# A change to a kernel

A Trainium2 kernel in raw Bass. Each change is traced through the code before it is run; then its result is given, and at the end why.

## The inputs

From the reference program:

~~~python
kernel_name = 'mk_prb_d1_jaxref_r4_5f4b47'
~~~

The reference program's inputs, by name, type and shape:

~~~text
L0_attn_x: float32 [4, 512, 512]
L0_attn_W_in: float32 [512, 512]
L0_attn_W_out: float32 [512, 512]
L0_attn_decay: float32 [512]
L0_attn_bias: float32 [512]
L0_ffn_wg_router: float32 [32, 512]
L0_ffn_w_gate: float32 [32, 512, 352]
L0_ffn_w_up: float32 [32, 512, 352]
L0_ffn_w_down: float32 [32, 352, 512]
L0_ffn_ws_gate: float32 [512, 704]
L0_ffn_ws_up: float32 [512, 704]
L0_ffn_ws_down: float32 [704, 512]
~~~

## The kernel

This version passes the check below. Parts that the changes do not touch are left out, as marked.

~~~python
from contextlib import ExitStack
import concourse.bass as bass
from concourse import mybir
F32 = mybir.dt.float32
F32R = mybir.dt.float32r
F16 = mybir.dt.float16
I16 = mybir.dt.int16
I32 = mybir.dt.int32
ALU = mybir.AluOpType
ACT = mybir.ActivationFunctionType
AX = mybir.AxisListType.X
P = 128
B, S, D = 4, 512, 512
# ... lines 14 to 17 left out
E, F, TOPK = 32, 352, 6
# ... lines 19 to 21 left out
FS_EVEN = FC * P
FS_ODD = 2 * F - FS_EVEN
FULL = (FC - 1) * P
WIDE = P // 2
NARROW = FLAST - WIDE
W_UP = DC * FULL
W_WIDE = 2 * W_UP
W_DOWN = W_WIDE + DC * P
# ... lines 30 to 33 left out
GU = DC * F
WW = 2 * GU + FC * D
PIECES = ((0, GU), (GU, 2 * GU), (2 * GU, WW))
# ... lines 37 to 41 left out
NB_BIG, NB_SMALL = 4, 3
HALF = P // 2
SQ = 32
QUARTERS = P // SQ
MAINB = HEAVY * NB_BIG + (E - HEAVY) * NB_SMALL
# ... lines 47 to 50 left out
ROW = D + E
SCORES = E + 2
BITS = 9
SH = 2 * B - 1
CLOSE = SH + E
UNITS = CLOSE + 1
BATCH = (B - 1,) + tuple(range(B - 1))
TURNED = B - 1
def rank_of(u):
    return u - SH
def shared(u):
    return u < SH or u == CLOSE
def x_half(u):
    return u // 2 % 2 if u < SH else rank_of(u) % 2
def tokens(u):
    return S if shared(u) else SLOTS[rank_of(u)]
def blocks(u):
    return TPB if shared(u) else NB_BIG if rank_of(u) < HEAVY else NB_SMALL
def block_rows(u, t):
    return min(P, tokens(u) - t * P)
def blocks_before(u):
    return sum(blocks(i) for i in range(SH, u))
def gather_rows(u, t):
    return -(-block_rows(u, t) // SQ) * SQ
def weights_ready(u):
    return rank_of(u) + 1 + min(rank_of(u) + 1, HEAVY)
def ends_half(u):
    return not shared(u) and blocks(u) == NB_BIG
def column(u, t):
    return blocks_before(u) + t
def shared_tile(t):
    return TPB * BATCH[t // TPB] + t % TPB
def weight_set(u):
    return u % 2 if u < SH else 2 + rank_of(u)
# ... lines 85 to 102 left out
def gate_done(q):
    return q + 1 - min(B - 1, (q + 1) // 6) - (q > 3 * CLOSE + 1)
# ... lines 105 to 108 left out
def down_loads(n):
    return 2 * raw_loads(n) + (n >= 1 and raw_half(n) == 0) + (n == weight_set(CLOSE))
def xring_loads(t, first):
    return first + t // 4
def build(nc, x, w_in, w_out, decay, bias, wg, w_gate, w_up, w_down, ws_gate, ws_up, ws_down, out,
          xn_rows, table):
    with ExitStack() as ctx:
# ... lines 116 to 161 left out
        xn_all = sb("xnT", [P, 2 * DC * S + 2 * NB_BIG * ROW])
        xnT = xn_all[:, 0:B * DC * S].rearrange("p (b c s) -> p b c s", b=B, c=DC)
# ... lines 164 to 202 left out
        rank_eid = sb("rank_eid", [P, E], I32)
        cnt_i = sb("cnt_i", [P, 4], I32)
        ids = sb("ids", [P, COLS], I32)
        wts = sb("wts", [P, MAINB])
# ... lines 207 to 209 left out
        xe = xn_all[:, 2 * DC * S:2 * DC * S + 2 * NB_BIG * ROW].rearrange("p (t r) -> p t r", r=ROW)
# ... lines 211 to 219 left out
        rows_at = bass.IndirectOffsetOnAxis
# ... lines 221 to 272 left out
        s_wu = sem("unit_weights_ready")
        s_wup = sem("end_weights_ready")
        s_pos = sem("positions_ready")
        s_order = sem("expert_order_ready")
# ... lines 277 to 293 left out
        s_gat = [[sem(f"gathered{i}_{t}") for t in range(4)] for i in range(2)]
# ... lines 295 to 326 left out
        XB_ALL = blocks_before(CLOSE)
        XT_ALL = TURNED + blocks_before(UNITS)
        SPLIT_ALL = splits_before(weight_set(CLOSE)) + len(pieces(CLOSE))
        def shared_down(s):
            lo = (2 * DC * FS_EVEN, 2 * GU)[s]
            return raw_all[:, lo:lo + FC * D]
# ... lines 333 to 375 left out
        def act_y(u, t):
            return (NB_BIG - 1) * rank_of(u) + t + 1
        def quarters(queue, u, which=range(QUARTERS)):
            par, last = x_half(u), blocks(u) - 1
            for t in range(blocks(u)):
                queue.wait_ge(s_gat[par][t], 16 * (rank_of(u) // 2 + 1))
            for a_ in which:
                for b in range(QUARTERS):
                    n = blocks(u) if b * SQ < block_rows(u, last) else last
                    queue.dma_start(xq[par][a_ * SQ:(a_ + 1) * SQ, 0:n, b, :],
                                    xe[b * SQ:(b + 1) * SQ, 4 * par:4 * par + n, a_ * P:(a_ + 1) * P]
                                    ).then_inc(s_xq[par], 16)
        @block.sync
        def _(sp):
            def load_tile(slot, src):
                sp.dma_start(xring[:, slot, :], src).then_inc(s_x[slot], 16)
            def tile_rows(dram, t):
                return dram[bass.ds(P * t, P), :]
            def load_set(h, before, g_src, u_src, d_src):
                for j, src in ((0, g_src), (1, u_src)):
                    if before is not None:
                        sp.wait_ge(s_w, gate_up_split(before))
                    lo, hi = PIECES[j]
                    sp.dma_start(raw[:, h, lo:hi].rearrange("p (c f) -> p c f", c=DC), src
# ... lines 400 to 402 left out
                lo, hi = PIECES[2]
                full = (FC - 1) * P
                sp.dma_start(raw[:, h, lo:hi - D].rearrange("p (c d) -> p c d", d=D),
                             d_src(0, full).rearrange("(c p) d -> p c d", p=P)).then_inc(s_ld[2][h], 16)
                sp.dma_start(raw[0:FLAST, h, hi - D:hi], d_src(full, F)).then_inc(s_ld[2][h], 16)
            def shared_set(s, before=None):
# ... lines 409 to 421 left out
                for at_ in range(0, P, f - FULL):
                    sp.dma_start(down[at_:at_ + f - FULL, FC - 1, :], ws_down[a + FULL:a + f, :]
# ... lines 424 to 429 left out
            def rank_set(r, before):
                e = sp.value_load(rank_eid[0:1, r:r + 1], min_val=0, max_val=E - 1)
# ... lines 432 to 483 left out
            sp.wait_ge(s_order, 1)
# ... lines 485 to 508 left out
            quarters(sp, CLOSE - 1)
            shared_set(1, CLOSE - 2)
# ... lines 511 to 513 left out
            sp.wait_ge(s_xt, TURNED + blocks_before(CLOSE - 1))
# ... lines 515 to 519 left out
            for t in range(TPB):
                sp.dma_start(xe[:, t, 0:D], tile_rows(x, last0 + t)).then_inc(s_xc, 16)
            more = sp.value_load(cnt_i[0:1, 0:1], min_val=0, max_val=XMAX)
# ... lines 523 to 528 left out
            with sp.If(more > 0):
                with sp.Fori(0, more) as k:
                    sp.wait_ge(s_w, SPLITS * k + SPLIT_ALL)
                    e = sp.value_load(eid[0:1, bass.ds(k, 1)], min_val=0, max_val=E - 1)
# ... lines 533 to 535 left out
        def _(pool):
# ... lines 537 to 544 left out
            pool.wait_ge(s_pool0, 2)
            def io(ap, pattern, base, mult):
                g.iota(ap, pattern=pattern, base=base, channel_multiplier=mult,
                       allow_small_or_imprecise_dtypes=True).then_inc(s_const, 1)
            io(iota_e[:], [[1, E]], 0, 0)
            io(blk128[:], [[P, XMAX]], 0, 0)
            io(here128[:], [[0, 1]], 0, P)
            io(first128[:, 0:HEAVY], [[NB_BIG * P, HEAVY]], 0, 0)
            io(first128[:, HEAVY:E], [[NB_SMALL * P, E - HEAVY]], HEAVY * NB_BIG * P, 0)
            io(no_token[:, 0:S], [[1, S]], T, 0)
            io(no_token[:, S:SEG], [[1, P]], T, 0)
            g.memset(one[:], 1.0).then_inc(s_const, 1)
            g.memset(ones[:], 1.0).then_inc(s_const, 1)
            g.memset(earlier[:], 1.0).then_inc(s_const, 1)
            g.memset(same_e[:], 0.0).then_inc(s_const, 1)
            g.memset(of_rank[:], 1.0).then_inc(s_const, 1)
            g.memset(scores[:, :, E:SCORES], -1.0).then_inc(s_const, 1)
            consts = 13
            def mark(ap, compare, fill, base, mult, step):
                nonlocal consts
                pool.wait_ge(s_const, consts)
                g.affine_select(out=ap, in_=ap, compare_op=compare, fill=fill, base=base,
                                pattern=[[step, ap.shape[1]]], channel_multiplier=mult
                                ).then_inc(s_const, 1)
                consts += 1
            mark(earlier[:], ALU.is_gt, 0.0, 0, -1, E)
            for b in range(B):
                mark(same_e[:], ALU.not_equal, 1.0, -E * b, 1, -1)
            for lo, nb, q0 in ((0, NB_BIG, 0), (HEAVY, NB_SMALL, HEAVY * NB_BIG)):
                ranks_of = of_rank[:, lo:lo + HEAVY]
                mark(ranks_of, ALU.is_gt, 0.0, 1 - q0, 1, -nb)
                mark(ranks_of, ALU.is_gt, 0.0, q0 + nb, -1, nb)
            pool.wait_ge(s_const, consts)
            g.tensor_tensor(by_e[:], same_e[:], iota_e[:], ALU.mult).then_inc(s_const, 1)
            pool.wait_ge(s_nat[1], 16)
            for dst in (xn_rows, out):
                w = dst.shape[1]
                pool.dma_start(dst[T:ROWS, :].rearrange("(a p) d -> p a d", p=P),
                               zrow[:, 0:w].unsqueeze(1).to_broadcast([P, 4, w])).then_inc(s_zero, 16)
            pool.dma_start(table.rearrange("(p s) one -> p (s one)", p=P), zrow).then_inc(s_zero, 16)
            pool.wait_ge(s_wd, 1)
            for j in range(TPB):
                pool.dma_start(xn_rows[0:T, D:ROW].rearrange("(b j p) e -> j p b e", b=B, j=TPB)[j],
                               wd[:].rearrange("p (j b e) -> p j b e", j=TPB, b=B)[:, j]
                               ).then_inc(s_wst, 16)
            pool.wait_ge(s_seg, 1)
            pool.wait_ge(s_zero, 48)
            for b in range(B):
                if b > 0:
                    pool.wait_ge(s_segst, 16 * b)
                at_ = slice(E * b, E * (b + 1))
                pool.indirect_dma_start(
                    out=table[:, :], in_=seg[at_, :], in_offset=None,
                    out_offset=rows_at(ap=seg_at[0:E, b:b + 1], axis=0)).then_inc(s_segst, 16)
            pool.wait_ge(s_segst, 16 * B)
            pool.dma_start(table.rearrange("(e s) one -> e (s one)", e=E)[:, CAP:CAP + P], seg[0:E, S:SEG]
                           ).then_inc(s_segst, 16)
            pool.wait_ge(s_segst, 16 * (B + 1))
            pool.wait_ge(s_row, 2)
            for i, n in ((0, MAINB), (1, XMAX)):
                pool.indirect_dma_start(
                    out=tabrow[0:n, i, :], out_offset=None, in_=table[:, :],
                    in_offset=rows_at(ap=row_at[0:n, i:i + 1], axis=0)).then_inc(s_tabl, 16)
            def gather(u):
                for t in range(blocks(u)):
                    n, col = gather_rows(u, t), column(u, t)
                    pool.indirect_dma_start(
                        out=xe[0:n, 4 * x_half(u) + t, :], out_offset=None, in_=xn_rows[:, :],
                        in_offset=bass.IndirectOffsetOnAxis(ap=ids[0:n, col:col + 1], axis=0),
                        bounds_check=ROWS - 1).then_inc(s_gat[x_half(u)][t], 16)
            def scatter(u):
                if u > SH:
                    pool.wait_ge(s_scat, 16 * blocks_before(u))
                for t in range(blocks(u)):
                    n, col = block_rows(u, t), column(u, t)
                    if t < NB_BIG - 1:
                        pool.wait_ge(s_ya, act_y(u, t))
                    else:
                        pool.wait_ge(s_yv, rank_of(u) + 1)
                    pool.indirect_dma_start(
# ... lines 625 to 639 stand in the diff
            for i in range(4):
                pool.wait_ge(s_xns[i], 16 * TILES // 4)
            pool.wait_ge(s_xt, TURNED)
# ... lines 643 to 652 stand in the diff
                        pool.wait_ge(s_sst[i], 16 * TPB)
                if u > SH:
                    scatter(u - 1)
            scatter(CLOSE - 1)
            def wait(semaphore, value):
                pool.wait_ge(semaphore, value)
                pool.sem_inc(s_turn, 1)
            more = pool.value_load(cnt_i[0:1, 0:1], min_val=0, max_val=XMAX)
            with pool.If(more > 0):
                pool.wait_ge(s_scat, 16 * XB_ALL)
                pool.wait_ge(s_fst, 16 * TPB)
                with pool.Fori(0, more) as k:
                    col = k + MAINB
                    g.tensor_copy(gidx[:], ids[:, bass.ds(col, 1)]).then_inc(s_gi, 1)
                    g.tensor_copy(sidx[:], ids[:, bass.ds(col, 1)]).then_inc(s_gi, 1)
                    wait(s_gi, 3 * k + 2)
                    wait(s_xt, k + XT_ALL)
                    pool.indirect_dma_start(
                        out=xe[:, 0, :], out_offset=None, in_=xn_rows[:, :],
                        in_offset=bass.IndirectOffsetOnAxis(ap=gidx[:], axis=0),
                        bounds_check=ROWS - 1).then_inc(s_xg, 16)
                    wait(s_xg, 16 * k + 16)
                    e = pool.value_load(eid[0:1, bass.ds(k, 1)], min_val=0, max_val=E - 1)
                    g.tensor_copy(swt[:], xe[:, 0, bass.ds(e + D, 1)]).then_inc(s_gi, 1)
                    g.tensor_copy(xe[:, 1, 0:D].rearrange("p (a i s) -> p a s i", a=QUARTERS, s=DC),
                                  xe[:, 0, 0:D].rearrange("p (a s i) -> p a s i", a=QUARTERS, s=DC)
                                  ).then_inc(s_xgn, 1)
                    wait(s_ya, k + (NB_BIG - 1) * E + 1)
                    pool.indirect_dma_start(
                        out=out[:, :], in_=y_sb[0], in_offset=None,
                        out_offset=bass.IndirectOffsetOnAxis(ap=sidx[:], axis=0),
                        bounds_check=ROWS - 1, compute_op=ALU.add).then_inc(s_scat, 16)
                    wait(s_scat, 16 * k + 16 * (XB_ALL + 1))
        @block.scalar
        def _(act):
            a = nc.scalar
            act.dma_start(wgT[:].rearrange("p c e -> p (c e)"), wg).then_inc(s_wgl, 16)
            act.dma_start(dec[:, 0, :], decay.rearrange("(p m) -> p m", m=DC)).then_inc(s_decl, 16)
            def copy(dst, src, scale=1.0):
                return a.activation(dst, src, ACT.Copy, scale=scale)
            def w_hi_piece(u, j):
                n = weight_set(u)
                half = raw_half(n)
                if j == DOWN:
                    act.wait_ge(s_ld[2][half], 16 * down_loads(n))
                else:
                    act.wait_ge(s_ld[min(j, UP)][half], 16 * raw_loads(n))
                if u >= SH:
                    act.wait_ge(s_dd if j == DOWN else s_ud,
                                3 * u if u == SH and j == NARROW_GU else 3 * (u - 1))
                copy(to_split(w_hi, u, j), from_raw(u, j)).then_inc(s_wh, 1)
            def deviation(t):
                act.wait_ge(s_var, t // 2 + 1)
                a.activation(std[:, t:t + 2], mv[:, t:t + 2, 1], ACT.Sqrt, bias=epst[:]
                             ).then_inc(s_std, 1)
            def normalise(t):
                act.wait_ge(s_norm, t // 2 + 1)
                if t >= 4:
                    act.wait_ge(s_byq, t - 3)
                    act.wait_ge(s_xnt, t - 3)
                a.activation(rows[:, t % 4, :], x_tile(t),
                             ACT.Identity, scale=rstd[:, t:t + 1], bias=nmr[:, t:t + 1]
                             ).then_inc(s_xn, 1)
            def reorder(t):
                act.wait_ge(s_xn, t + 1)
                if t >= 4:
                    act.wait_ge(s_xns[t % 4], 16 * (t // 4))
                copy(by_quarter[:, t % 4, :].rearrange("p (a s i) -> p a s i", a=QUARTERS, s=DC),
                     rows[:, t % 4, :].rearrange("p (a i s) -> p a s i", a=QUARTERS, s=DC)
                     ).then_inc(s_byq, 1)
            def xg_hi(i):
                if i == 1:
                    act.wait_ge(s_st, DC * B)
                else:
                    act.wait_ge(s_ud, 6 * (i - 1))
                copy(xT_hi[i % 2][:], xnT[:, BATCH[i]]).then_inc(s_xth, 1)
            def silu(q):
                u = q // 3
                if wide_only(u) and q % 3 == FC - 1:
                    act.wait_ge(s_ud, q + 1)
# ... lines 733 to 743 left out
            def silu_narrow(u):
                act.wait_ge(s_f, rank_of(u) + 1)
                n = tokens(u)
                a.activation(sg[P - NARROW:P, 0:n], h_sb[WIDE:FLAST, 0:n], ACT.Silu).then_inc(s_sgf, 1)
            def h_hi(q):
                act.wait_ge(s_h, q + 1)
                if q % 3 == 2 and not shared(q // 3):
                    act.wait_ge(s_he, rank_of(q // 3) + 1)
                n, k = tokens(q // 3), kf(q)
                if ends_half(q // 3):
                    full = (NB_BIG - 1) * P
# ... lines 755 to 885 left out
            def xt_hi(u, t):
# ... lines 887 to 889 left out
                copy(xT_hi[x_half(u)][:, :, t * P:t * P + n],
                     xT_raw[x_half(u)][:, :, t * P:t * P + n]).then_inc(s_xth, 1)
            def y_out(u, t):
                n, col = block_rows(u, t), column(u, t)
                act.wait_ge(s_yd, y_done(u, t))
                act.wait_ge(s_wu, weights_ready(u))
# ... lines 896 to 899 left out
                copy(y_sb[t][0:n, :], p_y[t][0:n, :], scale=wts[0:n, col:col + 1]).then_inc(s_ya, 1)
            def y_low(u):
                t = NB_BIG - 1
                n, col = block_rows(u, t), column(u, t)
                act.wait_ge(s_yd, y_done(u, t))
                act.wait_ge(s_wup, rank_of(u) + 1)
# ... lines 906 to 909 left out
                copy(y_sb[t][0:n, :], p_y[t][HALF:HALF + n, :], scale=wts[HALF:HALF + n, col:col + 1]
                     ).then_inc(s_ylo, 1)
            for u in range(UNITS):
                nxt = u + 1 if SH <= u + 1 < UNITS else None
                split = 1 if u == 0 else nxt
                early = nxt if u >= SH else None
                if u == SH - 1:
# ... lines 917 to 925 left out
                    for t in range(blocks(SH)):
# ... lines 927 to 932 left out
                if u == CLOSE:
                    for t in range(NB_SMALL):
# ... lines 935 to 953 left out
                if early is not None:
                    xt_hi(early, 0)
# ... lines 956 to 960 left out
                if early is not None:
                    xt_hi(early, 1)
                if u > SH:
                    if ends_half(u - 1):
# ... lines 965 to 971 left out
                if early is not None:
                    xt_hi(early, 2)
# ... lines 974 to 978 left out
                if early is not None and blocks(early) > 3:
                    xt_hi(early, 3)
# ... lines 981 to 985 left out
            more = act.value_load(cnt_i[0:1, 0:1], min_val=0, max_val=XMAX)
            with act.If(more > 0):
                with act.Fori(0, more) as k:
                    for j in (0, 1):
                        act.wait_ge(s_ld[j][0], 16 * (k + raw_loads(weight_set(CLOSE)) + 1))
                    act.wait_ge(s_ld[2][0], 32 * k + 16 * (down_loads(weight_set(CLOSE)) + 2))
# ... lines 992 to 1019 left out
        def _(pe):
# ... lines 1021 to 1115 left out
            def gate_up_pass(s, j, c, kc):
                lo = j * W_UP + kc * FULL + c * P
                return [w[:, s, lo:lo + P] for w in (w_hi, w_lo)]
            def wide_pass(s, kc):
                lo = W_WIDE + kc * P
                return [w[:, s, lo:lo + P] for w in (w_hi, w_lo)]
# ... lines 1122 to 1152 left out
            def gate_up(u, c, halves=(GATE, UP)):
# ... lines 1154 to 1159 left out
                for j in halves:
# ... lines 1161 to 1165 left out
                    elif j == 0 and c == 1 and u > SH:
                        pe.wait_ge(s_f, rank_of(u))
                    elif j == 0 and c == 1 and u > 0 and full_last(u - 1):
                        pe.wait_ge(s_h, q - 1)
                    elif j == 1 and c == 0 and u > SH:
                        pe.wait_ge(s_he, rank_of(u))
# ... lines 1172 to 1179 left out
            def x_of(u):
                return xT_hi[x_half(u)], xT_lo[x_half(u)]
            def down(u, c, tiles=None):
# ... lines 1183 to 1186 left out
                if ends_half(u):
# ... lines 1188 to 1191 left out
                lo = W_DOWN + c * D
                for t in tiles or range(blocks(u)):
                    if first:
                        y_free(u, t)
                    if ends_half(u) and t == NB_BIG - 1:
                        t_.matmul(p_y[t][:], hT_end[0:k, q % 2, :], w_hi[0:k, u % 2, lo:lo + D],
                                  start=first, stop=False)
                        mm = t_.matmul(p_y[t][:], hT_end[0:k, q % 2, :], w_lo[0:k, u % 2, lo:lo + D],
                                       start=False, stop=last)
                    elif wide_only(u) and last:
                        t_.matmul(p_y[t][:], hT_hi[:, q % 2, t * P:(t + 1) * P],
                                  w_hi[:, u % 2, lo:lo + D], start=False, stop=False)
                        mm = t_.matmul(p_y[t][:], hT_hi[:, q % 2, t * P:(t + 1) * P],
                                       w_lo[:, u % 2, lo:lo + D], start=False, stop=True)
                    else:
                        mm = three(p_y[t][:],
                                   [v[0:k, q % 2, t * P:(t + 1) * P] for v in (hT_hi, hT_lo)],
                                   [w[0:k, u % 2, lo:lo + D] for w in (w_hi, w_lo)], first, last)
                    if last:
                        mm.then_inc(s_yd, 1)
                if tiles and tiles[-1] < blocks(u) - 1:
# ... lines 1213 to 1217 left out
            def y_free(u, t):
# ... lines 1219 to 1225 left out
                elif t < NB_BIG - 1:
                    pe.wait_ge(s_ya, act_y(u - 1, t))
                else:
                    pe.wait_ge(s_yv, min(rank_of(u), HEAVY))
# ... lines 1230 to 1234 left out
            for u in range(CLOSE):
# ... lines 1236 to 1246 left out
            gate_up(CLOSE, 0, (GATE,))
            down(CLOSE - 1, 2)
            gate_up(CLOSE, 0, (UP,))
            gate_up(CLOSE, 1)
            down(CLOSE, 0)
            gate_up(CLOSE, 2)
            down(CLOSE, 1, range(TPB - 1))
            down(CLOSE, 2, range(TPB - 1))
            down(CLOSE, 1, (TPB - 1,))
            down(CLOSE, 2, (TPB - 1,))
            pe.wait_ge(s_route, 1)
            more = pe.value_load(cnt_i[0:1, 0:1], min_val=0, max_val=XMAX)
            with pe.If(more > 0):
                with pe.Fori(0, more) as k:
                    pe.wait_ge(s_xgn, k + 1)
                    pe.wait_ge(s_xt, k + XT_ALL)
                    for c in range(DC):
                        last = t_.transpose(p_tx[:, c * P:(c + 1) * P], xe[:, 1, c:D:DC], ident[:])
# ... lines 1265 to 1267 left out
                    for c in range(FC):
# ... lines 1269 to 1286 left out
                        if c == 0:
                            pe.wait_ge(s_ya, k + (NB_BIG - 1) * E)
                            pe.wait_ge(s_fin, TPB)
                        lo = W_DOWN + c * D
                        mm = three(p_y[0][:], [v[0:kk, c % 2, 0:P] for v in (hT_hi, hT_lo)],
                                   [w[0:kk, 0, lo:lo + D] for w in (w_hi, w_lo)],
# ... lines 1293 to 1298 left out
        def _(dve):
# ... lines 1300 to 1305 left out
            def low(dst, src, hi):
                return v.tensor_tensor(dst, src, hi, ALU.subtract)
# ... lines 1308 to 1345 left out
            def over_e(ap):
                return ap.unsqueeze(2).to_broadcast([P, TILES, E])
            def down_rows(ap):
                return ap.unsqueeze(1).to_broadcast([P, E, E])
            def along_rows(ap):
                return ap.unsqueeze(2).to_broadcast([P, E, E])
# ... lines 1352 to 1426 left out
            def expert_order():
                for lo in (0, E // 2):
                    rs = slice(lo, lo + E // 2)
                    by_rank = rc.rearrange("p (r e) -> p r e", e=E)
                    link(v.tensor_tensor(by_rank, rank.unsqueeze(1).to_broadcast([P, E // 2, E]),
                                         iota_e[:, rs].unsqueeze(2).to_broadcast([P, E // 2, E]),
                                         ALU.is_equal))
                    link(v.tensor_tensor(by_rank, by_rank,
                                         iota_e[:].unsqueeze(1).to_broadcast([P, E // 2, E]), ALU.mult))
                    link(v.tensor_reduce(tmp[:, rs], by_rank, AX, ALU.add))
                v.tensor_copy(rank_eid[:], tmp).then_inc(s_order, 1)
# ... lines 1438 to 1469 left out
            def extra_experts(k0):
                w = TE // E
                link(v.tensor_tensor(ie(rc), xend.unsqueeze(1).to_broadcast([P, w, E]),
                                     blk128[:, k0:k0 + w].unsqueeze(2).to_broadcast([P, w, E]),
# ... lines 1474 to 1493 left out
            def narrow_sum(u):
                n, p = tokens(u), p_gu[(2 * (3 * u + FC - 1) + 1) % 3]
                dve.wait_ge(s_nl, rank_of(u) + 1)
                v.tensor_tensor(h_sb[WIDE:P, 0:n], p[0:WIDE, 0:n], h_sb[WIDE:P, 0:n], ALU.add
                                ).then_inc(s_f, 1)
            def narrow_h(u):
                n = tokens(u)
                dve.wait_ge(s_sgf, rank_of(u) + 1)
                v.tensor_tensor(h_sb[WIDE:FLAST, 0:n], sg[P - NARROW:P, 0:n], h_sb[P - NARROW:P, 0:n],
                                ALU.mult).then_inc(s_h, 1)
            def h_lo(q):
                dve.wait_ge(s_hth, q + 1)
                n, k = tokens(q // 3), kf(q)
                if ends_half(q // 3):
                    full = (NB_BIG - 1) * P
# ... lines 1509 to 1511 left out
                    low(hT_end[0:k, q % 2, HALF:HALF + n - full], h_sb[0:k, full:n],
# ... lines 1513 to 1595 left out
            st_lo(1)
            scan_of(2, 0)
            scan_of(2, 1)
            dense_weights()
            scan_of(2, 2)
            w_lo_piece(0, GATE)
            w_lo_piece(0, UP)
            scan_of(2, 3)
            places()
            constants()
            st_lo(2)
            scan_of(3, 0)
            shift(0)
            scan_of(3, 1)
            load_order()
            scan_of(3, 2)
            main_slots()
            scan_of(3, 3)
            extra_slots()
            shift(1)
            shift(2)
            st_lo(3)
            w_lo_piece(0, WIDE_GU)
            w_lo_piece(0, NARROW_GU)
            mult(0)
            h_lo(0)
            w_lo_piece(0, DOWN)
            expert_order()
            dve.wait_ge(s_biasl, 16)
            def squares(u, t):
                n = gather_rows(u, t)
                if t == 0:
                    dve.wait_ge(s_ud, 3 * (u - 1))
                    if u == CLOSE:
                        dve.wait_ge(s_xqc, 16 * QUARTERS)
                    else:
                        dve.wait_ge(s_xq[x_half(u)], 16 * QUARTERS * QUARTERS * (rank_of(u) // 2 + 1))
                v.transpose(
                    xT_raw[x_half(u)][:, :, t * P:t * P + n].rearrange("p s (b j) -> p b s j", j=SQ),
                    xq[x_half(u)][:, t, 0:n // SQ, :].rearrange("p b (s i) -> p b s i", s=DC)
                ).then_inc(s_sq, 1)
            def xt_lo(u, t):
                i = blocks_before(u) + t
                n = block_rows(u, t)
                at_ = slice(t * P, t * P + n)
                dve.wait_ge(s_xth, TURNED + i + 1)
                low(xT_lo[x_half(u)][:, :, at_], xT_raw[x_half(u)][:, :, at_],
                    xT_hi[x_half(u)][:, :, at_]).then_inc(s_xt, 1)
            def y_half(u):
                t = NB_BIG - 1
                n, col = block_rows(u, t), column(u, t)
                dve.wait_ge(s_ylo, rank_of(u) + 1)
                v.scalar_tensor_tensor(out=y_sb[t][0:n, :], in0=p_y[t][0:n, :],
                                       scalar=wts[0:n, col:col + 1], in1=y_sb[t][0:n, :],
                                       op0=ALU.mult, op1=ALU.add).then_inc(s_yv, 1)
            def shared_bias(t):
                dve.wait_ge(s_xres[t % 4], 16 * (t // 4 + 1))
                link(v.tensor_tensor(y_sb[t % 4], y_sb[t % 4], bias_b[:], ALU.add))
                dve.wait_ge(s_x[t % 4], 16 * (TILES // 4 + t // 4))
                v.tensor_tensor(xring[:, t % 4, :], xring[:, t % 4, :], y_sb[t % 4], ALU.add
                                ).then_inc(s_xbias, 1)
            def shared_out(t):
                if t < TILES - TPB:
                    dve.wait_ge(s_xbias, t + 1)
                else:
                    dve.wait_ge(s_x[t % 4], 16 * (TILES // 4 + t // 4))
                dve.wait_ge(s_yd, t + 1)
                v.tensor_tensor(xring[:, t % 4, :], p_y[t % 4][:], xring[:, t % 4, :], ALU.add
                                ).then_inc(s_ysh, 1)
            def closing_bias(t):
                dve.wait_ge(s_xc, 16 * TPB)
                link(v.tensor_tensor(xe[:, t, 0:D], xe[:, t, 0:D], bias_b[:], ALU.add))
            def closing_x(t):
                dve.wait_ge(s_x[t], 16 * (TILES // 4 + B))
                link(v.tensor_tensor(xring[:, t, :], xring[:, t, :], xe[:, t, 0:D], ALU.add))
            def closing_out(t):
                dve.wait_ge(s_yd, y_done(CLOSE, t))
                v.tensor_tensor(xring[:, t, :], p_y[t][:], xring[:, t, :], ALU.add).then_inc(s_fin, 1)
            def table_out():
                dve.wait_ge(s_tabt, 1)
# ... lines 1676 to 1686 stand in the diff
                2: (lambda: shift(7), lambda: shift(8), segments),
                3: (main_rows, extra_rows, lambda: extra_experts(0), lambda: extra_experts(TILES)),
                4: (lambda: extra_experts(2 * TILES), lambda: extra_experts(3 * TILES), extra_blocks),
            }
            for u in range(UNITS):
                nxt = u + 1 if SH <= u + 1 < UNITS else None
                split = 1 if u == 0 else nxt
                early = nxt if u >= SH else None
                if u == SH - 1:
                    w_lo_piece(SH, GATE)
                    w_lo_piece(SH, UP)
                    mult(3 * u)
                    h_lo(3 * u)
                    w_lo_piece(SH, WIDE_GU)
                    for t in range(TPB * (u // 2 - 1), TPB * (u // 2)):
                        shared_out(t)
                    mult(3 * u + 1)
                    h_lo(3 * u + 1)
                    w_lo_piece(SH, DOWN)
                    for t in range(blocks(SH)):
                        squares(SH, t)
                        if t > 0:
                            xt_lo(SH, t - 1)
                    xt_lo(SH, blocks(SH) - 1)
# ... lines 1711 to 1716 stand in the diff
                    h_lo(3 * u)
                    for t in range(TPB):
                        closing_bias(t)
                    mult(3 * u + 1)
                    h_lo(3 * u + 1)
                    closing_x(0)
                    closing_x(1)
                    wide_h(u)
                    h_lo(3 * u + 2)
                    closing_x(2)
                    closing_x(3)
                    for t in range(TPB):
                        closing_out(t)
                    continue
                if u > 0:
                    mult(3 * u)
                if u == SH - 2:
                    table_out()
                if u < SH and u % 2 == 1:
                    for t in range(TPB * (u // 2), TPB * (u // 2 + 1)):
                        shared_bias(t)
                if early is not None:
                    squares(early, 0)
                if u > 0:
                    h_lo(3 * u)
                if split is not None:
# ... lines 1743 to 1748 stand in the diff
                if early is not None:
                    xt_lo(early, 1)
                if u > SH and ends_half(u - 1):
                    y_half(u - 1)
                if 2 <= u <= SH and (u % 2 == 0 or u == SH):
                    for t in range(TPB * ((u + 1) // 2 - 1), TPB * ((u + 1) // 2)):
                        shared_out(t)
                if u < SH - 1 and u % 2 == 0:
                    xg_lo(u // 2 + 1)
                if early is not None:
                    squares(early, 2)
                mult(3 * u + 1)
                if early is not None:
                    xt_lo(early, 2)
                h_lo(3 * u + 1)
                if early is not None and blocks(early) > 3:
                    squares(early, 3)
                if split is not None:
                    w_lo_piece(split, WIDE_GU)
                    if not wide_only(split):
                        w_lo_piece(split, NARROW_GU)
                if early is not None and blocks(early) > 3:
                    xt_lo(early, 3)
                for step in routing.get(u, ()):
                    step()
                if full_last(u):
                    mult(3 * u + 2)
                else:
                    wide_h(u)
                if split is not None:
                    w_lo_piece(split, DOWN)
                if u >= SH:
# ... lines 1781 to 1788 stand in the diff
                    for j in range(SPLITS):
                        dve.wait_ge(s_wh, SPLITS * k + SPLIT_ALL + j + 1)
                        low(split_part(w_lo, 0, j), raw_part(0, j), split_part(w_hi, 0, j)
                            ).then_inc(s_w, 1)
                    dve.wait_ge(s_xth, k + XT_ALL + 1)
                    low(xT_lo[0][:, :, 0:P], p_tx[:].rearrange("p (c t) -> p c t", c=DC),
                        xT_hi[0][:, :, 0:P]).then_inc(s_xt, 1)
                    for c in range(FC):
                        qk = 3 * k + 3 * UNITS + c
                        kk = kf(3 * SH + c)
                        dve.wait_ge(s_sg, qk + 1)
                        dve.wait_ge(s_ud, qk + 1)
                        dve.wait_ge(s_ht, qk)
                        p_g, p_u = p_gu[2 * c % 3], p_gu[(2 * c + 1) % 3]
                        if c < FC - 1:
                            v.tensor_tensor(h_sb[:, 0:P], sg[:, 0:P], p_u[:, 0:P], ALU.mult
                                            ).then_inc(s_h, 1)
                        else:
                            v.tensor_tensor(h_sb[0:WIDE, 0:P], sg[0:WIDE, 0:P], p_g[WIDE:P, 0:P],
                                            ALU.mult).then_inc(s_he, 1)
                            dve.wait_ge(s_nl, k + E + 1)
                            v.tensor_tensor(h_sb[WIDE:P, 0:P], p_u[0:WIDE, 0:P], h_sb[WIDE:P, 0:P],
                                            ALU.add).then_inc(s_f, 1)
                            dve.wait_ge(s_sgf, k + E + 1)
                            v.tensor_tensor(h_sb[WIDE:FLAST, 0:P], sg[P - NARROW:P, 0:P],
                                            h_sb[P - NARROW:P, 0:P], ALU.mult).then_inc(s_h, 1)
                        dve.wait_ge(s_hth, qk + 1)
                        low(hT_lo[0:kk, c % 2, 0:P], h_sb[0:kk, 0:P], hT_hi[0:kk, c % 2, 0:P]
                            ).then_inc(s_ht, 1)
_INS = ("x", "W_in", "W_out", "decay", "bias")
_NAMES = ["L0_attn_" + n for n in _INS] + ["L0_ffn_" + n for n in
                                           ("wg_router", "w_gate", "w_up", "w_down", "ws_gate",
                                            "ws_up", "ws_down")]
def kernel(**inputs):
    import numpy as np
    import concourse.bacc as bacc
    from concourse.bass_utils import run_bass_kernel_spmd
    nc = bacc.Bacc("TRN2", target_bir_lowering=False, num_devices=1)
    arrays, args = {}, []
    for name in _NAMES:
        a = np.ascontiguousarray(inputs[name])
        if name == "L0_attn_x":
            a = a.reshape(T, D)
        elif name.endswith("W_in"):
            a = np.ascontiguousarray(a.reshape(P, DC, P, DC).transpose(2, 3, 1, 0)).reshape(P, DC * D)
        elif name.endswith("W_out"):
            a = np.ascontiguousarray(a.T).reshape(P, DC * D)
        elif name.endswith("wg_router"):
            a = np.ascontiguousarray(a.T).reshape(P, DC * E)
        arrays[name] = a
        args.append(nc.dram_tensor(name, a.shape, mybir.dt.from_np(a.dtype), kind="ExternalInput").ap())
    out = nc.dram_tensor("out", (ROWS, D), F32, kind="ExternalOutput").ap()
    xn_rows = nc.dram_tensor("xn_rows", (ROWS, ROW), F32, kind="Internal").ap()
    table = nc.dram_tensor("slot_table", (E * PITCH, 1), F32, kind="Internal").ap()
    build(nc, *args, out, xn_rows, table)
    r = run_bass_kernel_spmd(nc, [arrays], core_ids=[0])
    return r.results[0]["out"][0:T].reshape(B, S, D)
~~~

## The check

Each version is built for the chip and then run in the instruction-level simulator with its race detector on. The run must end, and the outputs must be finite and agree with the reference within bounds. A version can fail by a data race, a semaphore race, a deadlock, NaN or inf, wrong values, a read of memory that it has not written, or a refusal by the build. The simulator fills memory that was never written with NaN and refuses most reads of bytes that still belong to an earlier tile.

## Change 1, to the kernel above

~~~diff
--- before.py
+++ after.py
@@ -625,15 +625,6 @@
                         out=out[:, :], in_=y_sb[t][0:n, :], in_offset=None,
                         out_offset=bass.IndirectOffsetOnAxis(ap=ids[0:n, col:col + 1], axis=0),
                         bounds_check=ROWS - 1, compute_op=ALU.add).then_inc(s_scat, 16)
-            def weights(u):
-                e = pool.value_load(rank_eid[0:1, rank_of(u):rank_of(u) + 1], min_val=0, max_val=E - 1)
-                for t in range(blocks(u)):
-                    pool.wait_ge(s_gat[x_half(u)][t], 16 * (rank_of(u) // 2 + 1))
-                for lo, hi in ((0, NB_SMALL), (NB_SMALL, blocks(u))):
-                    if lo < hi:
-                        n, col, at_ = gather_rows(u, hi - 1), column(u, lo), 4 * x_half(u)
-                        g.tensor_copy(wts[0:n, col:col + hi - lo].unsqueeze(2),
-                                      xe[0:n, at_ + lo:at_ + hi, bass.ds(e + D, 1)]).then_inc(s_wu, 1)
             pool.wait_ge(s_tab, 2)
             pool.wait_ge(s_wst, 16 * TPB)
             pool.wait_ge(s_order, 1)
@@ -643,10 +634,11 @@
             gather(SH)
             gather(SH + 1)
             for u in range(SH, CLOSE):
-                weights(u)
                 if u + 2 < CLOSE:
                     pool.wait_ge(s_xt, TURNED + blocks_before(u + 1))
                     pool.wait_ge(s_wu, weights_ready(u))
+                    if ends_half(u):
+                        pool.wait_ge(s_wup, rank_of(u) + 1)
                     gather(u + 2)
                 if u == SH + 1:
                     for i in range(4):
@@ -1676,11 +1668,19 @@
                 for lo, hi in ((0, MAINB), (MAINB, COLS)):
                     v.tensor_copy(ids[:, lo:hi], p_tx[:, lo:hi]).then_inc(s_tab, 1)
                 v.memset(hT_end[:].bitcast(F32), 0.0).then_inc(s_pad, 1)
-            def end_weights(u):
-                col = column(u, NB_BIG - 1)
-                dve.wait_ge(s_wu, weights_ready(u))
-                n = gather_rows(u, NB_BIG - 1)
-                v.tensor_copy(wts[HALF:HALF + n, col:col + 1], wts[0:n, col:col + 1]).then_inc(s_wup, 1)
+            def weights(u):
+                e = dve.value_load(rank_eid[0:1, rank_of(u):rank_of(u) + 1], min_val=0, max_val=E - 1)
+                for t in range(blocks(u)):
+                    dve.wait_ge(s_gat[x_half(u)][t], 16 * (rank_of(u) // 2 + 1))
+                for lo, hi in ((0, NB_SMALL), (NB_SMALL, blocks(u))):
+                    if lo < hi:
+                        n, col, at_ = gather_rows(u, hi - 1), column(u, lo), 4 * x_half(u)
+                        v.tensor_copy(wts[0:n, col:col + hi - lo].unsqueeze(2),
+                                      xe[0:n, at_ + lo:at_ + hi, bass.ds(e + D, 1)]).then_inc(s_wu, 1)
+                if ends_half(u):
+                    v.tensor_copy(wts[HALF:HALF + n, col:col + 1].unsqueeze(2),
+                                  xe[0:n, at_ + NB_SMALL:at_ + NB_BIG, bass.ds(e + D, 1)]
+                                  ).then_inc(s_wup, 1)
             routing = {
                 0: (lambda: shift(3), lambda: shift(4)),
                 1: (lambda: shift(5), lambda: shift(6)),
@@ -1711,6 +1711,8 @@
                     mult(3 * u + 2)
                     w_lo_piece(SH, NARROW_GU)
                     h_lo(3 * u + 2)
+                    dve.wait_ge(s_order, 1)
+                    weights(SH)
                     continue
                 if u == CLOSE:
                     mult(3 * u)
@@ -1743,6 +1745,8 @@
                     w_lo_piece(split, GATE)
                 if early is not None:
                     xt_lo(early, 0)
+                    if early < CLOSE:
+                        weights(early)
                     squares(early, 1)
                 if split is not None:
                     w_lo_piece(split, UP)
@@ -1781,8 +1785,6 @@
                     narrow_sum(u)
                     narrow_h(u)
                 h_lo(3 * u + 2)
-                if ends_half(u):
-                    end_weights(u)
             more = dve.value_load(cnt_i[0:1, 0:1], min_val=0, max_val=XMAX)
             with dve.If(more > 0):
                 with dve.Fori(0, more) as k:
~~~

### Trace

Step 1. The diff, hunk by hunk.
- Hunk 1 (Pool) deletes Pool's `weights(u)`: a `value_load` of `rank_eid`, waits on `s_gat[x_half(u)][t]`, one or two copies of an `xe` column into `wts`, each incrementing `s_wu`.
- Hunk 2 (Pool loop) drops the call and adds `pool.wait_ge(s_wup, rank_of(u) + 1)` before `gather(u + 2)` when `ends_half(u)`.
- Hunk 3 (DVE) replaces `end_weights` by a DVE `weights(u)`. It has the same copies, plus a third from `xe` into `wts[HALF:HALF + n, col:col + 1]` that increments `s_wup`.
- Hunk 4 adds `dve.wait_ge(s_order, 1)` and `weights(SH)` at the end of the `u == SH - 1` branch.
- Hunk 5 adds `weights(early)` after `xt_lo(early, 0)` when `early < CLOSE`.
- Hunk 6 deletes the `end_weights(u)` call.

Step 2. Constants. B = 4 gives SH = 7, CLOSE = 39, UNITS = 40. The `of_rank` marks cover E = 32 in two spans of HEAVY, so HEAVY = 16. Ranks 0 to 15 have four blocks and ranks 16 to 31 have three. `weights_ready` is 2 for u = 7, 4 for u = 8, 32 for u = 22, 33 for u = 23, 48 for u = 38.

Step 3. Is each unit's weight made exactly once and in order? Branch u = 6 calls `weights(7)`. Iteration u = 7 has `early` = 8, u = 8 has 9, and u = 37 has 38. At u = 38 `early` = 39 and `early < CLOSE` is false. The 32 calls give 16*2 + 16*1 = 48 increments of `s_wu` and 16 of `s_wup`, in rank order from one engine. They match the thresholds above and the last `s_wup` wait of 16.

Step 4. Is `rank_eid` ready for the DVE register load? `expert_order()` runs before the unit loop and ends with `v.tensor_copy(rank_eid[:], tmp).then_inc(s_order, 1)`. A register load is done by the sequencer, so queue position alone would not protect it. `dve.wait_ge(s_order, 1)` stands before the first load, and nothing printed rewrites `rank_eid`.

Step 5. Can DVE block on `s_gat`? For u = 7, Pool has issued `gather(SH)` and `gather(SH + 1)` without needing any `s_wu`. `squares(SH, t)` comes earlier in the same branch and waits on `s_xq[x_half(u)]`, whose DMAs come from `quarters`, which first waits on every `s_gat[par][t]` at `16 * (rank_of(u) // 2 + 1)`. The DVE waits use the same values, already met. In the loop, `squares(early, 0)` precedes `weights(early)` and waits for all QUARTERS*QUARTERS pieces of that unit. No longer wait is introduced there.

Step 6. Can Pool block? At u = 7 it needs `s_xt` >= TURNED + 4, `s_wu` >= 2 and `s_wup` >= 1. DVE supplies them in branch u = 6 with `xt_lo(7, 0..3)` and then `weights(7)`, and `gather(9)` follows. DVE needs `gather(9)` at iteration 8. At Pool u = 8, the needs are blocks_before(9) = 8, `s_wu` >= 4 and `s_wup` >= 2; all arise in DVE iteration 7, before `gather(10)` is needed in iteration 9. At Pool u = 22 the needs are 32 and `s_wup` 16, made in iteration 21. For u = 36, the last with a gather, `s_wu` >= 46 is made in iteration 35. Every producer lies in an earlier DVE iteration than its consumer. Pool's scatters come after the gather in its loop, as before.

Step 7. ScalarE waits. `y_out(u, t)` needs `weights_ready(u)` and `y_low(u)` needs `rank_of(u) + 1` of `s_wup`. Both now appear in DVE iteration u - 1, whereas the old `s_wup` came at the end of iteration u. The wait arrives earlier, so no cycle is added through `y_free` or `y_half`. The omitted ScalarE call lines cannot run these for u before `s_yd` of u.

Step 8. Reuse of `xe`. Removing Pool's `weights` takes away its own waits on `s_gat`. Could `gather(u + 2)` overlap `gather(u)` in the same half? Pool waits `s_wu` at `weights_ready(u)`, and DVE increments only after its waits on every `s_gat[x_half(u)][t]`, so writes and increments are ordered. Does that wait cover the third read of `xe`? The third copy increments only `s_wup`, and the added `s_wup` wait covers exactly it. For light units there is no third copy.

Step 9. Late writers of `xe`. Units 37 and 38 have no following gather. The closing `sp.dma_start(xe[:, t, 0:D], ...)` writes columns 0:D, while the weights read column D + e, so bytes are disjoint; it also follows `s_xt` of TURNED + `blocks_before(CLOSE - 1)`, after `weights(37)` in DVE order. The extra loop gathers `xe[:, 0, :]` and writes `xe[:, 1, 0:D]` after `s_scat` >= 16 * XB_ALL. Each scatter waited for `s_ya`, and that came after ScalarE's `s_wu` wait for its unit. The chain therefore reaches the last DVE reads.

Step 10. Operands. The third copy has output [n, 1, 1] and input `xe[0:n, at_ + 3:at_ + 4, ds(e + D, 1)]`, also [n, 1, 1]. After the loop `n`, `col` and `at_` hold the (3, 4) values, since a heavy unit has four blocks. The output starts at partition 64, the input at 0, with the same n as the removed `end_weights`. `y_low` takes rows HALF to HALF + n, so n is at most 64 and the target is disjoint from `wts[0:n, col]`. All operands are fp32 in SBUF with a single tensor input, so the different-quadrant two-input hang in the Trainium skill's VectorE page does not arise. The start is a register offset in elements, in the form Pool used.

Step 11. Same-engine read on DVE. `y_half` reads `wts[0:n, col:col + 1]` as a pointer scalar, now written by DVE itself without a `link`. The skill warns that the DRAIN does not make a back-to-back read after write safe, though one intervening DVE op removes the staleness. Here the third copy follows the write and increments `s_wup`. ScalarE's `y_low` waits for it before raising `s_ylo`, on which `y_half` waits. VectorE's queue is strict FIFO, and dozens of DVE instructions lie between. ScalarE's own read in `y_low` is the third copy's output, ordered by `s_wup` directly. The three `y_out` calls cover the first two copies through `s_wu`.

Step 12. Does the third copy depend on the second? The old one read `wts` and had to wait for it. The new one reads `xe`, so consecutive copies share no written byte.

Step 13. Weighing. Counts, order, reuse and shapes all close. The riskiest new access is the third copy's read of `xe`, closed by `pool.wait_ge(s_wup, rank_of(u) + 1)`. Some risk remains in the `y_half` scalar chain and in register use on DVE. The forecast is that this version passes.

Verdict before the run: it passes the check (chance of passing: 85 in 100).

### Result

The version passed the check. It also gave the right result on a Trainium2 chip.

## Why change 1 passed

A near version failed with a data race:

~~~text
RaceCondition: Single-core race (core 0)
WRITE(xnT) without proper synchronization with prior op READ(xnT) which is DVE instruction #384, but this WRITE is only synchronized with DVE instructions through #383. The current op is SDMA packets on SWDGE queue 0 (qPoolDynamic) engines 0,1,2,3,4,5,6,7,8,9,10,11,12,13,14,15 (#25 on engine 0).
Prior Instruction I-11484 : DVE TensorCopy out=[dt.float32@wts_set+7171:[[112, 64], [1, 1]]] in=[dt.float32@xnT_set:R[DVE_tmp_11482][[8448, 64], [1, 1]]]  update:S[end_weights_ready]++1
[cut]
~~~

From that version to this one:

~~~diff
--- before.py
+++ after.py
@@ -638,4 +638,6 @@
                     pool.wait_ge(s_xt, TURNED + blocks_before(u + 1))
                     pool.wait_ge(s_wu, weights_ready(u))
+                    if ends_half(u):
+                        pool.wait_ge(s_wup, rank_of(u) + 1)
                     gather(u + 2)
                 if u == SH + 1:
~~~

The most breakable place is reuse of `xe`. `weights(u)` now ends, for a four-block unit, with a third DVE copy that reads `xe[0:n, at_ + NB_SMALL:at_ + NB_BIG, bass.ds(e + D, 1)]` and increments only `s_wup`. `gather(u + 2)` writes the same half of `xe` again. `pool.wait_ge(s_wu, weights_ready(u))` reaches only the first two copies. `if ends_half(u):` with `pool.wait_ge(s_wup, rank_of(u) + 1)` covers the third.

The near version differs only by lacking those two lines. Its message shows the open read: DVE instruction #384, I-11484, a TensorCopy of 64 rows that updates `end_weights_ready`, the name behind `s_wup`. Its output offset 7171 is 64*112 + 3, so row HALF, column 3 of `wts`, which is unit SH. The write is ordered only through #383, likely the second copy. The write is a qPoolDynamic DMA, likely the block-3 gather of `gather(SH + 2)`.

The deciding rule, from the code and the message, is that a wait on an engine's increments does not cover a read that this engine issues after the last increment it counts. Before the change the third copy read `wts`, so Pool needed no such wait. The `s_wu` and `s_wup` counts end at 48 and 16. Pool's own waits on them go up to 46 and 16, and the increments for unit u are made in DVE iteration u - 1.

The trace in hindsight. The forecast was right. Step 8 decided it: it asked whether the `s_wu` wait covers the third read of `xe`, answered that the copy "increments only `s_wup`", and found the added wait. The near run confirms that.

Step 9 is false in one phrase, "Each scatter waited for `s_ya`": the block with `t` = 3 takes `pool.wait_ge(s_yv, rank_of(u) + 1)`. The chain still closes, since `y_half` waits for `s_ylo`, and `y_low` for `s_wup`.

Recounted and sound: 48 and 16 increments; thresholds 2, 4, 32, 33, 46 and 48; last gathering unit 36. Step 2 inferred HEAVY = 16 from the marks; the message's row stride of 112 agrees. Steps 7 and 11 lean on left-out ScalarE call sites. The passes settle the remaining doubts about the `y_half` scalar and DVE register use for these inputs.

To carry over. When a copy's source moves from a private buffer to a ring slot that a DMA refills, list every reader of that slot and check that the refilling queue's waits reach each reader, directly or through a chain.
